# A change to a kernel

A Trainium2 kernel in raw Bass. Each change is traced through the code before it is run; then its result is given, and at the end why.

## The inputs

From the reference program:

~~~python
kernel_name = 'mk_gnn_preln_d4_gnn_r32_426ea2'
~~~

The reference program's inputs, by name, type and shape:

~~~text
x: float32 [3125, 128]
src: int32 [50000]
dst: int32 [50000]
edge_attr_64: float32 [50000, 64]
L0_gnn_W: float32 [128, 128]
L0_gnn_b: float32 [128]
L0_gnn_gamma: float32 [128]
L0_gnn_beta: float32 [128]
L1_gnn_Wq: float32 [128, 128]
L1_gnn_bq: float32 [128]
L1_gnn_Wk: float32 [128, 128]
L1_gnn_bk: float32 [128]
L1_gnn_Wv: float32 [128, 128]
L1_gnn_bv: float32 [128]
L1_gnn_We: float32 [64, 128]
L1_gnn_Wskip: float32 [128, 128]
L1_gnn_bskip: float32 [128]
L1_gnn_g1: float32 [128]
L1_gnn_b1: float32 [128]
L1_gnn_g2: float32 [128]
L1_gnn_b2: float32 [128]
L1_gnn_Wf1: float32 [128, 512]
L1_gnn_bf1: float32 [512]
L1_gnn_Wf2: float32 [512, 128]
L1_gnn_bf2: float32 [128]
L2_gnn_fc1_w: float32 [384, 128]
L2_gnn_attn_l1: float32 [3, 128]
L2_gnn_attn_r1: float32 [3, 128]
L2_gnn_res1_w: float32 [384, 128]
L2_gnn_bias1: float32 [3, 128]
L2_gnn_fc2_w: float32 [128, 384]
L2_gnn_attn_l2: float32 [1, 128]
L2_gnn_attn_r2: float32 [1, 128]
L2_gnn_res2_w: float32 [128, 384]
L2_gnn_bias2: float32 [1, 128]
L3_gnn_Wl0: float32 [128, 128]
L3_gnn_Wr0: float32 [128, 128]
L3_gnn_b0: float32 [128]
L3_gnn_g0: float32 [128]
L3_gnn_be0: float32 [128]
L3_gnn_rm0: float32 [128]
L3_gnn_rv0: float32 [128]
L3_gnn_Wl1: float32 [128, 128]
L3_gnn_Wr1: float32 [128, 128]
L3_gnn_b1: float32 [128]
L3_gnn_g1: float32 [128]
L3_gnn_be1: float32 [128]
L3_gnn_rm1: float32 [128]
L3_gnn_rv1: float32 [128]
~~~

## The kernel

This version passes the check below. Parts that the changes do not touch are left out, as marked.

~~~python
from contextlib import ExitStack
import concourse.bass as bass
import numpy as np
from concourse import mybir
F32 = mybir.dt.float32
BF16 = mybir.dt.bfloat16
I32 = mybir.dt.int32
ALU = mybir.AluOpType
ACT = mybir.ActivationFunctionType
AX_X = mybir.AxisListType.X
P = 128
N, E, D, ED = 3125, 50000, 128, 64
NT = -(-N // P)
NP = NT * P
TURN = 4
TURNS = [(t, min(t + TURN, NT)) for t in range(0, NT, TURN)]
# ... lines 17 to 32 left out
DG = 4
NGRP = -(-N // DG)
STEPS = CH + NGRP - 2
HALF = NGRP // 2
KEYS = NT * DG
BATCH = 8
# ... lines 39 to 46 stand in the diff
RB = 8
PIECES = NT // HI
XW = 3 * D + 2
# ... lines 50 to 57 stand in the diff
class Count:
    def __init__(self, sem, passes, n):
        self.sem = sem
        self.base = {p: n * i for i, p in enumerate(passes)}
    def at(self, p, i, back=0):
        return self.base[p] + i - back + 1
class RingSignal:
    def __init__(self, sems, passes, dmas=1, n=NG):
        self.sems, self.ring, self.each = sems, len(sems), 16 * dmas
        self.base, self.total = {}, [0] * len(sems)
        for p in passes:
            self.base[p] = list(self.total)
            for g in range(n):
                self.total[g % self.ring] += self.each
    def of(self, r):
        return self.sems[r % self.ring]
    def at(self, p, g, before=0):
        return (g // self.ring + 1 - before) * self.each + self.base[p][g % self.ring]
class Steps:
    def __init__(self, names, base, turns=1):
        assert len(set(names)) == len(names), names
        self.base, self.n = base, len(names)
        self.index = {name: i for i, name in enumerate(names)}
        self.end = base + turns * self.n
    def at(self, name, turn=0):
        return self.base + self.index[name] + turn * self.n
def ticks(stages):
    for i in range(-2, NPR + 2):
        for what, per, off in stages:
# ... lines 87 to 91 left out
        self.sem, self.n, self.place, self.seq = sem, 0, {}, {}
# ... lines 93 to 101 left out
    def at(self, stage, name, j=NJ - 1):
        return self.place[stage, name, j]
# ... lines 104 to 107 left out
def gnn_stack_kernel(nc, out, x, src, dst, edge_attr_64, **w):
    ctx = ExitStack()
    with ctx:
        def sb(name, shape, dt=F32):
            return ctx.enter_context(nc.sbuf_tensor(name, shape, dt))
        def sem(name):
            return ctx.enter_context(nc.semaphore(name))
# ... lines 115 to 125 left out
        adj_hbm = hbm("adj_hbm", [NC, P, KEYS * P], BF16)
# ... lines 127 to 144 left out
        vdeg = sb("vdeg", [P, NC, DG], BF16)
# ... lines 146 to 170 left out
        a1 = sb("a1", [P, 2, H2])
# ... lines 172 to 190 left out
        step_i = sb("step_i", [P, 3, NC], I32)
        step_f = sb("step_f", [P, 3, NC])
        grp_row = sb("grp_row", [P, max(b - a for a, b in SPAN)])
        er_all = {"gat1": sb("er_all1", [P, NT, H2]), "gat2": sb("er_all2", [P, NT, 2])}
        def carve(t, items, start=0):
            at, got = start, {}
            for k, (parts, dims, dt) in items.items():
                n = int(np.prod(dims)) * (2 if dt == BF16 else 4) // 4
                v = t[0:parts, at:at + n]
                v = v if dt == F32 else v.bitcast(dt)
                letters = "abcd"[:len(dims)]
                got[k] = v.rearrange(f"p ({' '.join(letters)}) -> p {' '.join(letters)}", **dict(zip(letters, dims)))
                at += n
            return got
        arena = sb("arena", [P, 29476])
# ... lines 206 to 235 left out
        neg_b = place(22525, P, 2, H2, TURN * P)
        pos_b = place(25597, P, 2, H2, TURN * P)
# ... lines 238 to 252 left out
        adj_v = 2 * KEYS * P // 2
        xs0 = carve(arena, {"xs": (P, (NT, XW), BF16)}, adj_v)["xs"]
        vrow_at = adj_v + NT * XW // 2
# ... lines 256 to 261 stand in the diff
        look = carve(arena, {"cmp": (P, (NC, CH - 1), F32), "val_i": (P, (CH,), I32), "val_f": (P, (CH,), F32),
                             }, 8000)
        cmp, val_i, val_f = (look[k] for k in ("cmp", "val_i", "val_f"))
        work = carve(arena, {"iota_rep": (P, (P, BATCH), BF16), "lo_t": (P, (NC, P), BF16), "key_t": (P, (NC, P), BF16),
                             "hot_e": (P, (3, P, BATCH), BF16), "hot_k": (P, (3, KEYS, BATCH), BF16),
                             "dst_row": (P, (UNROLL, GC, P), I32)}, work_at)
# ... lines 268 to 270 left out
        hist_at = work_at + P * BATCH // 2 + NC * P
        hists = carve(arena, {"hot_lo": (P, (2, P, WIDE), BF16), "hot_hi": (P, (2, NT, WIDE), BF16)}, hist_at)
        hot_lo, hot_hi = hists["hot_lo"], hists["hot_hi"]
        agg_t = carve(arena, {"agg_t": (P, (NP,), F32)})["agg_t"]
        ring_at = 25 * (D + 1) + 7
# ... lines 276 to 286 stand in the diff
        sel_of = {"gcn": sel_early, "sage1": sel_late, "sage2": sel_late}
        xs_of = {"gcn": xs0, "sage1": xs1, "sage2": xs1}
        prep = carve(agg, {k: (CQ, (QA, P), dt) for k, dt in (("src_r", I32), ("dst_r", I32), ("prev_r", I32),
# ... lines 290 to 299 left out
        by_block = carve(h_sb[:, :, :].rearrange("p t c -> p (t c)"), {
# ... lines 301 to 304 left out
        by_node = carve(scratch, {k: (P, (NP,), F32) for k in ("nodes", "held", "run")})
        nodes, held, run = (by_node[k] for k in ("nodes", "held", "run"))
        ps = ctx.enter_context(nc.psum_tensor("ps", [P, 8 * BANK], F32))
        def bank(b, n=1):
            return ps[:, b * BANK:(b + n) * BANK]
# ... lines 310 to 326 left out
        same_out = RingSignal([sem(f"same_out{i}") for i in range(4)], ("gcn",))
        dst_row_in = RingSignal([sem(f"dst_row_in{i}") for i in range(4)], ("gcn",))
# ... lines 329 to 339 left out
        built = sem("built")
        adj_done = sem("adj_done")
        adj_out = [sem(f"adj_out{i}") for i in range(2)]
# ... lines 343 to 349 stand in the diff
        attr_t_done = Count(sem("attr_t_done"), ("attn",), NG)
        attr_sb_done = Count(sem("attr_sb_done"), ("attn",), NG)
        e_done = Count(sem("e_done"), ("attn",), NG)
# ... lines 353 to 369 left out
        col_ps, col_ex, col_done, col_back, col_out = (sem(f"col_{k}") for k in ("ps", "ex", "done", "back", "out"))
# ... lines 371 to 378 left out
        pe_o, act_o, dve_o, pool_o = (Order(sem(f"node_{e}")) for e in ("pe", "act", "dve", "pool"))
# ... lines 380 to 425 left out
        in_c, s_in = own_chain("s_in", ["ps", "by_dl", "tiny", "read", "cum_ps", "tot", "cum", "max", "scan", "ex", "last"])
# ... lines 427 to 470 left out
        def _(sp):
# ... lines 472 to 534 left out
            assert loads[0] == LOADED, loads
# ... lines 536 to 551 left out
                    sp.wait_ge(same_done.sem, same_done.at("gcn", g, UNROLL))
# ... lines 553 to 555 left out
            def store_same(g):
                r = g % UNROLL
                sp.wait_ge(same_done.sem, same_done.at("gcn", g))
                sp.dma_start(same_hbm[g:g + 1].rearrange("g p (k c) -> (g p) k c", k=GC), same_b[:, r, :, :])\
# ... lines 560 to 566 stand in the diff
                sp.dma_start(flat[at].rearrange("p (a n) -> p a n", n=wide),
                             zrow[:, 0:wide].rearrange("p (a n) -> p a n", a=1).to_broadcast([P, n // wide, wide]))\
                  .then_inc(s_zero, 16)
# ... lines 570 to 575 left out
            for g in range(NG):
# ... lines 577 to 584 left out
                if kept < NC - 1 and g == ((kept + 1) * PER + 3) * 2 // 3:
# ... lines 586 to 592 left out
            for r in range(2):
                sp.wait_ge(adj_out[r], 16 * (NC // 2))
# ... lines 595 to 652 left out
                sp.wait_ge(dve_o.sem, dve_o.at("gcn", "tab", j))
# ... lines 654 to 661 left out
            for j in range(NJ):
                sp.wait_ge(feat_out, TURNS[j][1])
                store_row(node_rows(row_tab["gat2"], j), tiles(tab_gat1, j))
# ... lines 665 to 678 stand in the diff
            for j in range(NJ):
                t0, t1 = TURNS[j]
                sp.wait_ge(dve_o.sem, dve_o.at("sage2", "yx", j))
                if t1 * P <= N:
                    load(out[t0 * P:t1 * P, :].rearrange("(t p) n -> p t n", p=P), x_sb[:, t0:t1, :])
                else:
                    assert t1 - t0 == 1
                    load(out[full:N, :], x_sb[0:N - full, t0, :])
            landed()
        @block.gpsimd
        def _(pool):
# ... lines 690 to 697 left out
            g.memset(upper[:, :], 1.0)
            g.memset(eps_c[:, :], EPS)
            g.memset(pad_i[:, 0:1], -1)
# ... lines 701 to 707 stand in the diff
             .then_inc(s_steps, 1)
            pool.wait_ge(s_steps, c.at("pads"))
            g.affine_select(out=ident[:, :], in_=ident[:, :], compare_op=ALU.not_equal, fill=1.0, base=0,
                            pattern=[[-1, P]], channel_multiplier=1)
            g.affine_select(out=upper[:, :], in_=upper[:, :], compare_op=ALU.is_ge, fill=0.0, base=0,
                            pattern=[[1, P]], channel_multiplier=-1).then_inc(s_steps, 1)
            pool.wait_ge(s_steps, c.at("sort_in"))
            unsorted_pool = pool.value_load(unsorted_i[0:1, 0:1], min_val=0, max_val=EP)
            with pool.If(unsorted_pool > 0):
# ... lines 717 to 725 left out
                g.iota(run[:, :].bitcast(I32), pattern=[[1, NP]], base=0, channel_multiplier=0).then_inc(s_sort_pool, 1)
# ... lines 727 to 766 left out
            g.memset(xs0[:, :, 3 * D:XW], 1.0).then_inc(s_small, 1)
# ... lines 768 to 791 left out
                pool.wait_ge(dve_o.sem, dve_o.at("gcn", "skp", j))
# ... lines 793 to 837 left out
        def _(act):
            a = nc.scalar
            def copy(o, i):
                return a.activation(o, i, ACT.Copy)
# ... lines 842 to 873 left out
            copy(w2[:, :, D:D + 2], bank(1)[:, 400:406].rearrange("p (h l) -> p h l", l=2)).then_inc(s_wts, 1)
# ... lines 875 to 888 left out
            copy(lo_t[:, :, :].rearrange("p c s -> p (c s)"), ps[:, 0:NC * P]).then_inc(keys_t, 1)
            act.wait_ge(keys_ps, 2)
            copy(key_t[:, :, :].rearrange("p c s -> p (c s)"), ps[:, 3 * BANK:3 * BANK + NC * P]).then_inc(keys_t, 1)
            def hi(j):
                act.wait_ge(dve_o.sem, dve_o.at("n0", "hn", j))
                copy(split_of(j, 0), tiles(hn, j)).then_inc(act_o.sem, 1)
            def mid(j):
                act.wait_ge(dve_o.sem, dve_o.at("n0", "r1", j))
                copy(split_of(j, 1), tiles(hn, j)).then_inc(act_o.sem, 1)
            act.wait_ge(s_brk, BRKS)
            for b in range(NB):
                ch, at = b // PER, b % PER * BATCH
                act.wait_ge(built, b + 1)
# ... lines 902 to 908 stand in the diff
                    step, j = act_o.seq["n0"][b]
                    (hi if step == "hi" else mid)(j)
                if b == NB // 2:
                    act.wait_ge(s_bn, bn_c.at("sd"))
                    a.activation(bn_a[:, :, :], bn_a[:, :, :], ACT.Sqrt).then_inc(s_bn, 1)
            act.wait_ge(adj_out[0], 16 * (NC // 2))
            def pick(i):
                for dl in range(DG):
                    act.wait_ge(picked, i * 2 * DG + dl + 1)
                    copy(agg_t[:, dl:HALF * DG:DG], bank(dl)[:, 0:HALF]).then_inc(agg_done, 1)
            def edge_pass(p):
# ... lines 920 to 926 left out
                def attr_sb(g):
# ... lines 928 to 930 left out
                    copy(at_t[:, g % 2, :], bank(0)[0:ED, :]).then_inc(attr_sb_done.sem, 1)
                def keep_max(i):
                    act.wait_ge(max_done.sem, max_done.at(p, i))
                    copy(edge_m[0:PB * heads, i, :], mx[0:PB * heads, i % 2, ::P - 1]).then_inc(kept_done.sem, 1)
# ... lines 935 to 947 left out
                def same_f32(g):
# ... lines 949 to 951 left out
                    copy(same_f[:, g % RB, :, :], same_b[:, g % UNROLL, :, :]).then_inc(same_f_done.sem, 1)
                def evac(g):
# ... lines 954 to 957 left out
                    copy(o_b[:, g % 2, 0:GC * W].rearrange("p (k c) -> p k c", k=GC), s).then_inc(evac_done.sem, 1)
# ... lines 959 to 972 left out
                def out_rows(ch):
                    act.wait_ge(col_back, col_at(p, ch))
                    b = bank(ch % 2)[0:CQ, :]
                    if ch == 0:
                        copy(r_rows[:, :, heads * nc_:W], b[:, 0:QA * heads].rearrange("t (a h) -> t a h", a=QA)).then_inc(col_out, 1)
                    else:
                        copy(r_rows[:, :, (ch - 1) * P:ch * P], b.rearrange("t (a c) -> t a c", a=QA)).then_inc(col_out, 1)
                for ch in range(1, col_chunks(p) + 1):
# ... lines 981 to 983 left out
                    copy(ex_sb[:, :, :], bank(4, 4).rearrange("p (a c) -> p a c", a=4)[:, :, 0:CH]).then_inc(col_ex, 1)
                    out_rows(ch - 1)
                out_rows(col_chunks(p))
            def deviation(stage, k, after):
                def step(j):
                    t0, t1 = TURNS[j]
                    act.wait_ge(dve_o.sem, dve_o.at(stage, after, j))
                    a.activation(sd[:, k, t0:t1], mv[:, k, t0:t1, 1], ACT.Sqrt, bias=eps_c[:, :]).then_inc(act_o.sem, 1)
# ... lines 992 to 999 left out
            def turned(stage, after, o, b):
                def step(j):
                    act.wait_ge(pe_o.sem, pe_o.at(stage, after, j))
                    copy(o(j), bank(b(j))[:, 0:count(j) * P]).then_inc(act_o.sem, 1)
                return step
            pick(0)
            act.wait_ge(s_in, in_c.at("ex"))
            a.activation(norm[:, 1, :], norm[:, 1, :], ACT.Sqrt).then_inc(s_norm, 1)
            act.wait_ge(s_load, LOADED)
            def scl(j):
                if j == 0:
                    act.wait_ge(adj_out[1], 16 * (NC // 2))
                    act.wait_ge(s_norm, norm_c.end + 1)
                act.wait_ge(pe_o.sem, pe_o.at("gcn", "lin", j))
# ... lines 1014 to 1028 left out
            in_turns(act_o, "attn", sda=deviation("attn", 0, "aga"), sdb=deviation("attn", 1, "agb"),
# ... lines 1030 to 1034 left out
                     g0=gelu(0), g1=gelu(1), g2=gelu(2), g3=gelu(3))
# ... lines 1036 to 1058 left out
            def high(stage, after_eng, after):
                def step(j):
                    act.wait_ge(after_eng.sem, after_eng.at(stage, after, j))
                    copy(xs1[:, TURNS[j][0]:TURNS[j][1], 0, :], tiles(h_sb, j)).then_inc(act_o.sem, 1)
                return step
            def middle(stage):
                def step(j):
                    act.wait_ge(dve_o.sem, dve_o.at(stage, "r1", j))
                    copy(xs1[:, TURNS[j][0]:TURNS[j][1], 1, :], tiles(part2, j)).then_inc(act_o.sem, 1)
# ... lines 1068 to 1085 left out
        def _(pe):
            mm = nc.tensor.matmul
            c = chains["prep"]
            pe.wait_ge(s_steps, c.at("look_ps"))
            mm(ps[0:1, 0:1], falls[:, :], ones[0:CQ, 0:1], start=True, stop=True).then_inc(s_steps, 1)
# ... lines 1091 to 1120 left out
            for h in range(H2):
                for l in range(2):
                    mm(ps[:, 400 + l * H2 + h:400 + l * H2 + h + 1], raw[:, h, :], a1[:, l, h:h + 1],
                       start=True, stop=True)
                i = mm(ps[:, BANK + 400 + 2 * h:BANK + 400 + 2 * h + 2], raw[:, 6 + h, :], a2[:, :], start=True, stop=True)
            i.then_inc(s_wts, 1)
            for turn in range(HTURNS):
                slot, n = turn % 2, min(WIDE, CH - turn * WIDE)
                pe.wait_ge(s_hot, turn + 1)
                for k in range(n):
                    i = mm(bank(7)[:, 0:NT], hot_lo[:, slot, :, k], hot_hi[:, slot, :, k],
# ... lines 1132 to 1142 left out
            def spmm(ch, dl):
                n = ch * DG + dl
                pe.wait_ge(adj_done, min(NB, (ch + 1) * PER))
                if n == 0:
                    pe.wait_ge(dve_o.sem, dve_o.at("n0", "r2"))
                    pe.wait_ge(s_small, 2)
# ... lines 1149 to 1156 stand in the diff
                pe.wait_ge(hot_done, b + 1)
                if b >= 2:
                    pe.wait_ge(adj_done, b - 1)
                for e in range(BATCH):
                    at = (b % 2 * 2 + e // 4) * BANK + e % 4 * KEYS
                    i = mm(ps[:, at:at + KEYS], hot_e[:, b % 3, :, e], hot_k[:, b % 3, :, e], start=True, stop=True)
                i.then_inc(built, 1)
                if b >= PER and b % 4 == 3:
                    spmm(b // PER - 1, b % PER // 4)
            def degrees(ch):
                for half in range(2):
                    a0, a1 = max(SPAN[ch][0], half * HALF), min(SPAN[ch][1], (half + 1) * HALF)
                    if a0 < a1:
                        off = SPAN_AT[ch] - SPAN[ch][0]
                        g0 = half * HALF
                        i = mm(bank(2 + half)[0:DG, a0 - g0:a1 - g0], vdeg[:, ch, :], sel_b[:, off + a0:off + a1],
                               start=ch == DEG_FROM[half], stop=ch == DEG_TO[half], skip_group_check=True)
# ... lines 1174 to 1189 stand in the diff
                    m = min(P, NGRP * DG - t * P)
                    i = mm(bank(7)[0:m, t:t + 1], by_dl[:, :, :].rearrange("d g e -> d (g e)")[:, t * P:t * P + m],
                           ones[0:DG, 0:1], start=True, stop=True)
                i.then_inc(s_in, 1)
            def in_sums():
                pe.wait_ge(s_in, in_c.at("cum_ps"))
                mm(bank(6)[:, 0:NT], upper[:, :], deg[:, 1, :], start=True, stop=True)
# ... lines 1197 to 1203 stand in the diff
                            pe.wait_ge(s_in, in_c.at("tiny"))
                        if i == 0 and (half, dl) == (1, 0):
                            in_degrees()
                        if i == 0 and (half, dl) == (1, 1):
                            in_sums()
                        if i == 0 and (half, dl) == (1, 2):
                            pe.wait_ge(s_in, in_c.at("max"))
                        g0, g1 = half * HALF, (half + 1) * HALF
                        use = [ch for ch in range(NC) if SPAN[ch][0] < g1 and SPAN[ch][1] > g0]
# ... lines 1213 to 1238 stand in the diff
                heads, cols, _ = WEIGHTED[p]
                kh = PB * heads
                n_er = starts[p].shape[1]
# ... lines 1242 to 1257 left out
                def edge_terms(g):
# ... lines 1259 to 1261 left out
                    for k in range(GC):
                        i = mm(bank((1, 6)[g % 2])[:, k * D:(k + 1) * D], at_t[:, g % 2, k * P:(k + 1) * P], w_e[:, :],
# ... lines 1264 to 1312 left out
                def spread_cols(ch):
# ... lines 1314 to 1316 left out
                    else:
# ... lines 1318 to 1323 left out
                        for e in range(4):
                            if p == "attn":
                                lhs = spread[:, :]
                            else:
                                lhs = bc(ident[0:heads, ch - 1:ch], [heads, P])
# ... lines 1329 to 1391 left out
            pe.wait_ge(dve_o.sem, dve_o.at("gcn", "skp"))
# ... lines 1393 to 1435 left out
            def feat(j):
                of_dve("gat1", "elu")(j)
                for k, t in enumerate(range(*TURNS[j])):
                    if t >= 2:
                        pe.wait_ge(feat_out, t - 1)
                    for h in range(H2):
                        i = mm(bank(6 + t % 2)[:, 0:2 * D + 2], part(pos_b[:, j % 2, h, :], k), w2[:, h, :],
# ... lines 1443 to 1446 left out
            for i, p in enumerate(("sage1", "sage2")):
                stream(i)
                pick(1 + i, p)
                def node_lin(name, after, lhs, b, rhs, freed):
                    def step(j):
                        after(j)
                        freed(j)
                        for k, t in enumerate(range(*TURNS[j])):
                            m = mm(part(bank(b), k), lhs(j, k, t), rhs, start=True, stop=True)
# ... lines 1456 to 1463 left out
        def _(dve):
            v = nc.vector
            tt, ts, stt = v.tensor_tensor, v.tensor_scalar, v.scalar_tensor_tensor
            for t in (src_r, dst_r, prev_r):
                v.memset(t[96:CQ, QA - 1, :], NP - 1)
            v.memset(prev_r[0:1, 0, 0:1], -1).then_inc(s_ends, 1)
            dve.wait_ge(s_steps, chains["prep"].at("iota_f"))
# ... lines 1471 to 1476 stand in the diff
            dve.wait_ge(s_steps, c.at("look_lt"))
            tt(brk_r[:, :, :], dst_r[:, :, :], prev_r[:, :, :], ALU.is_lt).then_inc(s_steps, 1)
            dve.wait_ge(s_steps, c.at("look_sum"))
# ... lines 1480 to 1485 left out
            with dve.If(unsorted_dve > 0):
# ... lines 1487 to 1490 left out
                with dve.Fori(0, CH) as i:
                    stt(held[:, :], nodes[:, :], dst_kf[:, bass.ds(i, 1)], held[:, :], ALU.is_equal, ALU.add)\
# ... lines 1493 to 1502 left out
            with dve.If(unsorted_dve > 0):
# ... lines 1504 to 1521 left out
                ts(rank_i[:, 1, :], rank[:, :], float(P), None, ALU.add).then_inc(s_sort_dve, 1)
                dve.wait_ge(s_sort_dve, 3 * CH + 6)
                ts(rank_i[:, 2, :], rank_i[:, 0, :], P - 1, None, ALU.bitwise_xor).then_inc(s_sort_dve, 1)
# ... lines 1525 to 1535 left out
            ts(part_i[:, 1, :], src_i[:, :], 7, None, ALU.logical_shift_right).then_inc(s_bits, 1)
# ... lines 1537 to 1539 left out
            ts(val_i[:, :], val_i[:, :], 2, None, ALU.logical_shift_right).then_inc(step_cmp, 1)
# ... lines 1541 to 1550 left out
            ts(step_i[:, 2, :], step_f[:, 1, :], 1.0, None, ALU.add).then_inc(step_idx, 1)
# ... lines 1552 to 1556 left out
            ts(brk_r[:, :, :], brk_r[:, :, :], -BIG, None, ALU.mult).then_inc(s_bits, 1)
# ... lines 1558 to 1579 left out
            ts(norm[:, 0, :], deg[:, 0, :], 1.0, None, ALU.max).then_inc(s_out, 1)
            dve.wait_ge(step_edges, 16 * 2 * NC)
            ts(lo_s[:, :, :].bitcast(I32), es[:, :, :], P - 1, None, ALU.bitwise_and)
            ts(key_i[:, :, :], es[:, :, :], 7, 2, ALU.logical_shift_right, ALU.logical_shift_left).then_inc(key_math, 1)
            dve.wait_ge(key_math, 1)
            v.tensor_copy(lo_s[:, :, :], lo_s[:, :, :].bitcast(I32))
            ts(es[:, :, :], ed[:, :, :], DG - 1, None, ALU.bitwise_and).then_inc(key_math, 1)
            dve.wait_ge(key_math, 2)
            tt(key_i[:, :, :], key_i[:, :, :], es[:, :, :], ALU.bitwise_or)
            ts(ed[:, :, :], ed[:, :, :], 2, None, ALU.logical_shift_right).then_inc(key_math, 1)
            dve.wait_ge(key_math, 3)
            tt(es[:, :, :].bitcast(F32), ed[:, :, :],
               bc(step_f[:, 2, :].rearrange("p (c a) -> p c a", a=1), [P, NC, P]), ALU.not_equal).then_inc(key_math, 1)
# ... lines 1593 to 1603 left out
            tt(span_m[:, 0, :], dst_fl[:, 0, :], dst_fl[:, 1, :], ALU.is_equal).then_inc(s_bnd, 1)
# ... lines 1605 to 1608 left out
            def by_node(j):
# ... lines 1610 to 1613 left out
                t0, t1 = TURNS[j]
                tt(tiles(hn, j), tiles(h_sb, j),
                   bc(norm[:, 0, t0:t1].rearrange("p (k c) -> p k c", c=1), [P, count(j), D]), ALU.mult).then_inc(dve_o.sem, 1)
# ... lines 1617 to 1639 left out
            split = [({"hn": by_node, "r1": rest, "r2": lowest}[name], j) for name, j in dve_o.seq["n0"]]
            in_loop = {b: [] for b in range(NB)}
            for k, step in enumerate(split[2:]):
                in_loop[2 + k * 16 // (len(split) - 2)].append(step)
            in_loop[NB // 2 - 4].append((bn_step, "var"))
            for k, name in enumerate(("rs", "a", "b1", "b2", "b3")):
                in_loop[NB // 2 + 4 + 2 * k].append((bn_step, name))
            def hot_steps(b):
                if b >= 3:
                    dve.wait_ge(built, b - 2)
                at = b * BATCH
                lo = lo_t[:, at // P, at % P:at % P + BATCH]
                key = key_t[:, at // P, at % P:at % P + BATCH]
                tt(hot_e[:, b % 3, :, :], iota_rep[:, :, :], bc(lo.rearrange("p (a s) -> p a s", a=1), [P, P, BATCH]),
                   ALU.is_equal)
                tt(hot_k[:, b % 3, :, :], iota_rep[:, 0:KEYS, :],
                   bc(key.rearrange("p (a s) -> p a s", a=1), [P, KEYS, BATCH]), ALU.is_equal).then_inc(hot_done, 1)
            def same(g):
# ... lines 1658 to 1660 left out
                    dve.wait_ge(same_out.of(r), same_out.at("gcn", g, 1))
                tt(same_b[:, r, :, :], dst_row[:, r, :, ::-1],
                   bc(dst_i[:, g * GC:(g + 1) * GC].rearrange("p (k c) -> p k c", c=1), [P, GC, P]), ALU.is_equal)\
# ... lines 1664 to 1677 stand in the diff
                i.then_inc(sel_done, 1)
            def pick(i):
                for dl in range(DG):
                    dve.wait_ge(picked, i * 2 * DG + DG + dl + 1)
                    v.tensor_copy(agg_t[:, HALF * DG + dl:NGRP * DG:DG], bank(4 + dl)[:, 0:HALF]).then_inc(agg_done, 1)
            dve.wait_ge(s_bnd, bnd_c.end)
            ts(span_m[:, 2:4, :], span_m[:, 0:2, :], -1.0, BIG, ALU.add, ALU.mult)
            v.tensor_copy(spread[:, :].rearrange("h (g c) -> h g c", c=C1),
                          bc(ident[0:H1, 0:H1].rearrange("h (g c) -> h g c", c=1), [H1, H1, C1]))
            for ch in range(NC):
                i = ts(step_f[:, 1, ch:ch + 1], step_f[:, 2, ch:ch + 1], float(-SPAN[ch][0]), None, ALU.add)
# ... lines 1689 to 1692 left out
            done = 0
            for b in range(NB):
# ... lines 1695 to 1699 left out
                if b >= PER + 5 and b % 4 == 1:
                    v_row(done)
                    done += 1
# ... lines 1703 to 1709 stand in the diff
            for half in range(2):
                i = tt(by_dl[:, half * HALF:(half + 1) * HALF, :],
                       bc(bank(2 + half)[0:DG, 0:HALF].rearrange("d (g e) -> d g e", e=1), [DG, HALF, DG]),
                       bc(ident[0:DG, 0:DG].rearrange("d (g e) -> d g e", g=1), [DG, HALF, DG]), ALU.mult)
            i.then_inc(s_in, 1)
            m = NGRP * DG - (NT - 1) * P
            dve.wait_ge(s_in, in_c.at("read"))
            v.tensor_copy(deg[:, 1, 0:NT - 1], bank(7)[:, 0:NT - 1])
            v.tensor_copy(deg[0:m, 1, NT - 1:NT], bank(7)[0:m, NT - 1:NT]).then_inc(s_in, 1)
            dve.wait_ge(s_in, in_c.at("tot"))
            v.tensor_copy(tot[:, :], bank(6)[:, 32:32 + NT]).then_inc(s_in, 1)
            v.tensor_copy(cum[:, :], bank(6)[:, 0:NT]).then_inc(s_in, 1)
            ts(norm[:, 1, :], deg[:, 1, :], 1.0, None, ALU.max).then_inc(s_in, 1)
            dve.wait_ge(s_in, in_c.at("scan"))
            v.tensor_tensor_scan(tot_x[:, :], ones[:, 0:NT], tot[:, :], 0.0, ALU.mult, ALU.add)
            v.reciprocal(cnt_r[:, :], norm[:, 1, :]).then_inc(s_in, 1)
            dve.wait_ge(s_in, in_c.at("ex"))
            tt(tot_x[:, :], tot_x[:, :], tot[:, :], ALU.subtract).then_inc(s_in, 1)
            dve.wait_ge(s_in, in_c.at("last"))
            tt(cum[:, :], tot_x[:, :], cum[:, :], ALU.add).then_inc(s_in, 1)
            dve.wait_ge(s_in, in_c.end)
            c = idx_c
            dve.wait_ge(s_idx, c.at("nz"))
            ts(n(0), deg[:, 1, :], 0.0, None, ALU.is_gt).then_inc(s_idx, 1)
# ... lines 1734 to 1738 left out
            ts(ni(1), ni(0), P - 1, None, ALU.bitwise_xor).then_inc(s_idx, 1)
# ... lines 1740 to 1742 left out
            stt(n(2), n(2), float(-EP), n(0), ALU.add, ALU.mult).then_inc(s_idx, 1)
            dve.wait_ge(s_idx, c.at("end_i"))
            ts(n(2), n(2), float(EP), None, ALU.add).then_inc(s_idx, 1)
            dve.wait_ge(s_idx, c.at("blk_i"))
            ts(ni(2), ni(0), 7, None, ALU.logical_shift_right).then_inc(s_idx, 1)
# ... lines 1748 to 1752 left out
            stt(n(4), n(3), float(P), n(4), ALU.mult, ALU.is_ge).then_inc(s_idx, 1)
# ... lines 1754 to 1756 left out
            stt(n(3), n(3), float(EP + P), n(2), ALU.add, ALU.subtract).then_inc(s_idx, 1)
# ... lines 1758 to 1766 left out
            ts(ni(4), ni(3), P - 1, None, ALU.bitwise_xor).then_inc(s_idx, 1)
# ... lines 1768 to 1771 left out
            ts(n(6), n(6), float(EP), None, ALU.add).then_inc(s_idx, 1)
# ... lines 1773 to 1782 left out
            def edge_pass(p):
# ... lines 1784 to 1878 left out
                ts(ex_h[0:heads, :, :], ex_h[0:heads, :, :], 0.0, None, ALU.min).then_inc(span_set, 1)
# ... lines 1880 to 1918 left out
            def inverse(stage, k, after):
                def step(j):
                    t0, t1 = TURNS[j]
                    dve.wait_ge(act_o.sem, act_o.at(stage, after, j))
                    v.reciprocal(rs[:, k, t0:t1], sd[:, k, t0:t1]).then_inc(dve_o.sem, 1)
                return step
            def offset(stage, k, after):
                def step(j):
                    t0, t1 = TURNS[j]
                    dve.wait_ge(dve_o.sem, dve_o.at(stage, after, j))
                    stt(nm[:, k, t0:t1], mv[:, k, t0:t1, 0], -1.0, rs[:, k, t0:t1], ALU.mult, ALU.mult).then_inc(dve_o.sem, 1)
# ... lines 1930 to 1942 left out
                dve.wait_ge(pool_o.sem, pool_o.at("gcn", "ba", j))
# ... lines 1944 to 1954 left out
            def weighted(p):
                heads, nc_, _ = WEIGHTED[p]
                W0 = heads * nc_
                def views(j):
                    t0, t1 = TURNS[j]
# ... lines 1960 to 1963 left out
                def den(j):
                    d, _, r0, _ = views(j)
                    if j == 0 and p == "attn":
                        dve.wait_ge(pool_o.sem, pool_o.at("gcn", "bsk"))
                    dve.wait_ge(agg_in[j], agg_at(p, j))
                    ts(r0, d, 0.5, None, ALU.max).then_inc(dve_o.sem, 1)
                def recip(j):
                    dve.wait_ge(dve_o.sem, dve_o.at(p, "den", j))
                    t0, t1 = TURNS[j]
                    v.reciprocal(rec[:, 1, t0 * heads:t1 * heads], rec[:, 0, t0 * heads:t1 * heads]).then_inc(dve_o.sem, 1)
# ... lines 1974 to 2012 left out
            sel("sage1")
            def split1(stage, after):
                def step(j):
                    dve.wait_ge(act_o.sem, act_o.at(stage, after, j))
                    tt(tiles(part2, j), tiles(h_sb, j), xs1[:, TURNS[j][0]:TURNS[j][1], 0, :], ALU.subtract)\
                        .then_inc(dve_o.sem, 1)
                return step
            def split2(stage):
                def step(j):
                    x_j = xs1[:, TURNS[j][0]:TURNS[j][1], :, :]
# ... lines 2023 to 2025 left out
            in_turns(dve_o, "gat2", **weighted("gat2"),
# ... lines 2027 to 2030 left out
                     nma=offset("gat2", 0, "rsa"), r1=split1("gat2", "hi"), r2=split2("gat2"))
            for i, p in enumerate(("sage1", "sage2")):
# ... lines 2033 to 2040 stand in the diff
                pick(1 + i)
                def yh(j):
# ... lines 2043 to 2047 left out
                if p == "sage1":
                    def hs(j):
                        dve.wait_ge(dve_o.sem, dve_o.at(p, "yb", j))
                        ts(tiles(h_sb, j), tiles(h_sb, j), 0.0, None, ALU.max).then_inc(dve_o.sem, 1)
                    in_turns(dve_o, p, yh=yh, ya=ya, yb=yb, hs=hs, r1=split1(p, "hi"), r2=split2(p))
# ... lines 2053 to 2074 left out
~~~

## The check

Each version is built for the chip and then run in the instruction-level simulator with its race detector on. The run must end, and the outputs must be finite and agree with the reference within bounds. A version can fail by a data race, a semaphore race, a deadlock, NaN or inf, wrong values, a read of memory that it has not written, or a refusal by the build. The simulator fills memory that was never written with NaN and refuses most reads of bytes that still belong to an earlier tile.

## Change 1, to the kernel above

~~~diff
--- before.py
+++ after.py
@@ -39,8 +39,13 @@
 NB = -(-STEPS // BATCH)
 PER = P // BATCH
 NC = -(-STEPS // P)
+LAST = P // DG
+UNITS = (NC - 1) * DG + 1
+assert STEPS - (NC - 1) * P <= LAST and NB * BATCH - (NC - 1) * P <= LAST
 SPAN = [(max(0, c * P - (CH - 2)), min(NGRP, (c + 1) * P)) for c in range(NC)]
 SPAN_AT = [sum(b - a for a, b in SPAN[:c]) for c in range(NC + 1)]
+ENDW = SPAN[NC - 1][1] - SPAN[NC - 1][0]
+SEL_W = SPAN_AT[NC] + (DG - 1) * ENDW
 HI = 5
 NPR = NG // 2
 PB = 2 * GC
@@ -50,8 +55,11 @@
 FULL = E // P
 WIDE = 2 * BATCH
 HTURNS = -(-CH // WIDE)
-DEG_LATE = NC - 1
+DEG_LATE = NC - 2
 RING = 9
+PIECE = [(c, t, t + HI) for c in range(NC - 1) for t in range(0, NT, HI)] + [(NC - 1, 0, 13), (NC - 1, 13, NT)]
+NPIECE = len(PIECE)
+LANDED = [max(i for i, q in enumerate(PIECE) if q[0] == c) + 1 for c in range(NC)]
 assert NG % 2 == 0 and CH % QA == 0 and CQ <= P
 def width(name):
     return WEIGHTED[name][0] * (WEIGHTED[name][1] + 1)
@@ -256,6 +264,7 @@
         hn = carve(arena, {"hn": (P, (NT, D), F32)}, vrow_at)["hn"]
         work_at = vrow_at + NC * DG * D
         adj = carve(arena, {"adj": (P, (2, KEYS, P), BF16)})["adj"]
+        adj_end = adj[:, (NC - 1) % 2, :, :].rearrange("p k s -> p (k s)")[:, 0:KEYS * LAST]
         early_steps = carve(arena, {"es": (P, (NC, P), I32), "ed": (P, (NC, P), I32), "key_i": (P, (NC, P), I32),
                                     "lo_s": (P, (NC, P), F32)}, vrow_at)
         es, ed, key_i, lo_s = (early_steps[k] for k in ("es", "ed", "key_i", "lo_s"))
@@ -276,11 +285,11 @@
         ring = carve(arena, {"ring": (P, (RING, HI * DG * P), BF16)}, ring_at)["ring"]
         late_v = ring_at + RING * HI * DG * P // 2
         late = carve(arena, {"v_rows": (P, (NC, DG, D), F32), "xs": (P, (NT, 3, D), BF16),
-                             "sel": (P, (SPAN_AT[NC],), F32)}, late_v)
+                             "sel": (P, (SEL_W,), F32)}, late_v)
         v_late, xs1, sel_late = (late[k] for k in ("v_rows", "xs", "sel"))
         part2 = carve(arena, {"part2": (P, (NT, D), F32)}, late_v)["part2"]
         v_early = carve(arena, {"v_rows": (P, (NC, DG, D), F32)}, vrow_at)["v_rows"]
-        sels = carve(arena, {"sel": (P, (SPAN_AT[NC],), F32), "sel_b": (P, (SPAN_AT[NC],), BF16)}, work_at)
+        sels = carve(arena, {"sel": (P, (SEL_W,), F32), "sel_b": (P, (SPAN_AT[NC],), BF16)}, work_at)
         sel_early, sel_b = sels["sel"], sels["sel_b"]
         by_dl = place(3200, DG, NGRP, DG)
         v_of = {"gcn": v_early, "sage1": v_late, "sage2": v_late}
@@ -343,7 +352,7 @@
         adj_in = [sem(f"adj_in{i}") for i in range(RING)]
         spmm_done = sem("spmm_done")
         v_done = sem("v_done")
-        sel_done = sem("sel_done")
+        sel_done, sel_zero = sem("sel_done"), sem("sel_zero")
         picked = sem("picked")
         agg_done = sem("agg_done")
         s_zero = sem("s_zero")
@@ -560,7 +569,11 @@
                   .then_inc(same_out.of(r), 16)
             def store_adj(ch):
                 sp.wait_ge(adj_done, min(NB, (ch + 1) * PER))
-                sp.dma_start(adj_hbm[ch], adj[:, ch % 2, :, :].rearrange("p k s -> p (k s)")).then_inc(adj_out[ch % 2], 16)
+                if ch < NC - 1:
+                    o, i = adj_hbm[ch], adj[:, ch % 2, :, :].rearrange("p k s -> p (k s)")
+                else:
+                    o, i = adj_hbm[ch, :, 0:KEYS * LAST], adj_end
+                sp.dma_start(o, i).then_inc(adj_out[ch % 2], 16)
             def zeros(t, parts, at, wide):
                 n = EP * t.shape[1] // P // parts
                 flat = t[0:EP, :].rearrange("(b p e) c -> b p (e c)", b=parts, p=P)
@@ -665,14 +678,12 @@
                 store_row(node_rows(er_tab["gat2"], j), tiles(er_all["gat2"], j))
             edge_pass("gat2")
             def load_adj(i):
-                def piece(n):
-                    if i or n >= RING:
-                        sp.wait_ge(spmm_done, NC * DG + i * NC * PIECES + n - RING + 1)
-                    sp.dma_start(ring[:, (i * NC * PIECES + n) % RING, :],
-                                 adj_hbm[n // PIECES, :, n % PIECES * HI * DG * P:(n % PIECES + 1) * HI * DG * P])\
-                      .then_inc(adj_in[(i * NC * PIECES + n) % RING], 16)
-                for n in range(NC * PIECES):
-                    piece(n)
+                for n, (ch, t0, t1) in enumerate(PIECE):
+                    u, step = i * NPIECE + n, (DG * P if ch < NC - 1 else P)
+                    if u >= RING:
+                        sp.wait_ge(spmm_done, UNITS + u - RING + 1)
+                    sp.dma_start(ring[:, u % RING, 0:(t1 - t0) * step], adj_hbm[ch, :, t0 * step:t1 * step])\
+                      .then_inc(adj_in[u % RING], 16)
             sp.wait_ge(s_steps, chains["x_gat2"].end)
             load_adj(0)
             load_adj(1)
@@ -701,7 +712,8 @@
             g.memset(pad_i[:, 1:2], NP - 1).then_inc(s_setup, 1)
             g.iota(node_i[:, :], pattern=[[P, NT]], base=0, channel_multiplier=1)
             g.iota(iota_i[:, :], pattern=[[1, P]], base=0, channel_multiplier=0)
-            g.iota(step_i[:, 0, :], pattern=[[P, NC]], base=0, channel_multiplier=1)
+            g.iota(step_i[:, 0, 0:NC - 1], pattern=[[P, NC - 1]], base=0, channel_multiplier=1)
+            g.iota(step_i[:, 0, NC - 1:NC], pattern=[[0, 1]], base=(NC - 1) * P, channel_multiplier=1)
             g.iota(block_i[:, :], pattern=[[1, CH]], base=1, channel_multiplier=0)
             g.memset(span_m[:, 1, :], 0.0)
             g.iota(grp_row[:, :].bitcast(I32), pattern=[[1, grp_row.shape[1]]], base=0, channel_multiplier=0)\
@@ -902,7 +914,11 @@
                 if b % PER == 0 and ch >= 2:
                     act.wait_ge(spmm_done, (ch - 1) * DG)
                     act.wait_ge(adj_out[ch % 2], 16 * (ch // 2))
-                copy(adj[:, ch % 2, :, at:at + BATCH].rearrange("p k (s e) -> p k s e", s=2),
+                if ch < NC - 1:
+                    o = adj[:, ch % 2, :, at:at + BATCH]
+                else:
+                    o = adj_end.rearrange("p (k s) -> p k s", s=LAST)[:, :, at:at + BATCH]
+                copy(o.rearrange("p k (s e) -> p k s e", s=2),
                      bank(b % 2 * 2, 2).rearrange("p (s c) -> p s c", s=2)[:, :, 0:BATCH // 2 * KEYS]
                      .rearrange("p s (e k) -> p k s e", k=KEYS)).then_inc(adj_done, 1)
                 if b < len(act_o.seq["n0"]):
@@ -1149,8 +1165,8 @@
                 if n >= 4:
                     pe.wait_ge(v_done, n - 3)
                 for t in range(NT):
-                    i = mm(bank(4 + n % 4)[:, 0:3 * D + 1], adj[:, ch % 2, t * DG + dl, :],
-                           xs0[:, t, 0:3 * D + 1], start=t == 0, stop=t == NT - 1)
+                    lhs = adj[:, ch % 2, t * DG + dl, :] if ch < NC - 1 else adj_end[:, t * P:(t + 1) * P]
+                    i = mm(bank(4 + n % 4)[:, 0:3 * D + 1], lhs, xs0[:, t, 0:3 * D + 1], start=t == 0, stop=t == NT - 1)
                 i.then_inc(spmm_done, 1)
             pe.wait_ge(keys_t, 2)
             for b in range(NB):
@@ -1174,16 +1190,18 @@
                 return i
             DEG_FROM = [min(c for c in range(NC) if SPAN[c][0] < (h + 1) * HALF and SPAN[c][1] > h * HALF) for h in range(2)]
             DEG_TO = [max(c for c in range(NC) if SPAN[c][0] < (h + 1) * HALF and SPAN[c][1] > h * HALF) for h in range(2)]
-            for n in range((NB // PER - 1) * DG + NB % PER // 4, NC * DG):
-                if n == NC * DG - 1:
+            for n in range((NB // PER - 1) * DG + NB % PER // 4, UNITS):
+                if n == UNITS - 1:
                     pe.wait_ge(sel_done, 1)
                     pe.wait_ge(adj_done, NB)
                     pe.wait_ge(v_done, DEG_LATE * DG)
                     for ch in range(DEG_LATE):
                         degrees(ch)
                 spmm(n // DG, n % DG)
-            pe.wait_ge(v_done, NC * DG)
-            degrees(NC - 1).then_inc(s_in, 1)
+            pe.wait_ge(v_done, UNITS)
+            for ch in range(DEG_LATE, NC):
+                i = degrees(ch)
+            i.then_inc(s_in, 1)
             def in_degrees():
                 pe.wait_ge(s_in, in_c.at("tiny"))
                 for t in range(NT):
@@ -1197,7 +1215,7 @@
                 mm(bank(6)[:, 32:32 + NT], ones[:, :], deg[:, 1, :], start=True, stop=True).then_inc(s_in, 1)
             def pick(i, p):
                 pe.wait_ge(sel_done, i + 1)
-                pe.wait_ge(v_done, [NC * DG, NC * DG + NC, NC * DG + 2 * NC][i])
+                pe.wait_ge(v_done, [UNITS, UNITS + NC, UNITS + 2 * NC][i])
                 for half in range(2):
                     for dl in range(DG):
                         if i == 0 and (half, dl) == (0, 2):
@@ -1213,26 +1231,27 @@
                         for ch in use:
                             a0, a1 = max(SPAN[ch][0], g0), min(SPAN[ch][1], g1)
                             off = SPAN_AT[ch] - SPAN[ch][0]
-                            i_ = mm(bank(half * 4 + dl)[:, a0 - g0:a1 - g0], v_of[p][:, ch, dl, :],
+                            if ch == NC - 1:
+                                off += dl * ENDW
+                            i_ = mm(bank(half * 4 + dl)[:, a0 - g0:a1 - g0], v_of[p][:, ch, dl if ch < NC - 1 else 0, :],
                                     sel_of[p][:, off + a0:off + a1], start=ch == use[0], stop=ch == use[-1],
                                     skip_group_check=True)
                         i_.then_inc(picked, 1)
                 pe.wait_ge(agg_done, (i + 1) * 2 * DG)
             def stream(i):
-                for n in range(NC * PIECES):
-                    u = i * NC * PIECES + n
-                    ch = n // PIECES
+                for n, (ch, t0, t1) in enumerate(PIECE):
+                    u = i * NPIECE + n
                     pe.wait_ge(adj_in[u % RING], 16 * (u // RING + 1))
                     if ch == 0:
                         stage = "gat2" if i == 0 else "sage1"
-                        pe.wait_ge(dve_o.sem, dve_o.at(stage, "r2", ((n + 1) * HI - 1) // TURN))
-                    if n % PIECES == 0 and ch >= 2:
-                        pe.wait_ge(v_done, NC * DG + i * NC + ch - 1)
-                    for t in range(HI):
-                        for dl in range(DG):
-                            h = n % PIECES * HI + t
-                            m = mm(bank(ch % 2 * 4 + dl)[:, 0:3 * D], ring[:, u % RING, (t * DG + dl) * P:(t * DG + dl + 1) * P],
-                                   xs1[:, h, :, :].rearrange("p s c -> p (s c)"), start=h == 0, stop=h == NT - 1)
+                        pe.wait_ge(dve_o.sem, dve_o.at(stage, "r2", (t1 - 1) // TURN))
+                    if t0 == 0 and ch >= 2:
+                        pe.wait_ge(v_done, UNITS + i * NC + ch - 1)
+                    for t in range(t0, t1):
+                        for dl in range(DG if ch < NC - 1 else 1):
+                            at = ((t - t0) * DG + dl if ch < NC - 1 else t - t0) * P
+                            m = mm(bank(ch % 2 * 4 + dl)[:, 0:3 * D], ring[:, u % RING, at:at + P],
+                                   xs1[:, t, :, :].rearrange("p s c -> p (s c)"), start=t == 0, stop=t == NT - 1)
                     m.then_inc(spmm_done, 1)
             def edge_pass(p):
                 W = width(p)
@@ -1471,6 +1490,10 @@
             v.tensor_copy(iota_row[:, :], iota_i[:, :])
             v.tensor_copy(iota_rep[:, :, :], bc(iota_i[:, :].rearrange("p (i a) -> p i a", a=1), [P, P, BATCH]))
             v.tensor_copy(step_f[:, 0, :], step_i[:, 0, :])
+            for d in range(1, DG):
+                ts(step_f[d * LAST:(d + 1) * LAST, 0, NC - 1:NC], step_i[d * LAST:(d + 1) * LAST, 0, NC - 1:NC],
+                   float(-d * LAST), None, ALU.add)
+            v.memset(vdeg[:, NC - 1, :], 0.0)
             v.tensor_copy(grp_row[:, :], grp_row[:, :].bitcast(I32)).then_inc(s_steps, 1)
             dve.wait_ge(s_edge_r, EDGE_R)
             c = chains["prep"]
@@ -1664,14 +1687,27 @@
                     .then_inc(same_done.sem, 1)
             def v_row(n):
                 dve.wait_ge(spmm_done, n + 1)
-                v.tensor_copy(vdeg[:, n // DG, n % DG:n % DG + 1], bank(4 + n % 4)[:, 3 * D:3 * D + 1])
+                if n < UNITS - 1:
+                    v.tensor_copy(vdeg[:, n // DG, n % DG:n % DG + 1], bank(4 + n % 4)[:, 3 * D:3 * D + 1])
+                else:
+                    for d in range(DG):
+                        rows_d = slice(d * LAST, (d + 1) * LAST)
+                        v.tensor_copy(vdeg[rows_d, NC - 1, d:d + 1], bank(4 + n % 4)[rows_d, 3 * D:3 * D + 1])
                 v.reduce_sum(v_early[:, n // DG, n % DG, :],
                              bank(4 + n % 4)[:, 0:3 * D].rearrange("p (s c) -> p c s", s=3), axis=AX_X).then_inc(v_done, 1)
             def sel(p):
+                v.memset(sel_of[p][:, SPAN_AT[NC - 1]:SEL_W], 0.0).then_inc(sel_zero, 1)
                 for ch in range(NC):
                     g0, g1 = SPAN[ch]
-                    i = ts(sel_of[p][:, SPAN_AT[ch]:SPAN_AT[ch + 1]], grp_row[:, 0:g1 - g0], step_f[:, 1, ch:ch + 1], None,
-                           ALU.is_equal)
+                    if ch < NC - 1:
+                        i = ts(sel_of[p][:, SPAN_AT[ch]:SPAN_AT[ch + 1]], grp_row[:, 0:g1 - g0], step_f[:, 1, ch:ch + 1],
+                               None, ALU.is_equal)
+                    else:
+                        dve.wait_ge(sel_zero, 1 if p == "gcn" else 2)
+                        for d in range(DG):
+                            rows_d, at = slice(d * LAST, (d + 1) * LAST), SPAN_AT[ch] + d * ENDW
+                            i = ts(sel_of[p][rows_d, at:at + ENDW], grp_row[rows_d, 0:ENDW], step_f[rows_d, 1, ch:ch + 1],
+                                   None, ALU.is_equal)
                     if p == "gcn":
                         i = ts(sel_b[:, SPAN_AT[ch]:SPAN_AT[ch + 1]], grp_row[:, 0:g1 - g0], step_f[:, 1, ch:ch + 1], None,
                                ALU.is_equal)
@@ -1703,7 +1739,7 @@
             dve.wait_ge(key_math, 5)
             dve.wait_ge(built, NB)
             sel("gcn")
-            for k in range(done, NC * DG):
+            for k in range(done, UNITS):
                 v_row(k)
             dve.wait_ge(adj_out[0], 16 * (NC // 2))
             dve.wait_ge(s_in, in_c.at("by_dl"))
@@ -2033,8 +2069,8 @@
                 if i == 1:
                     dve.sem_inc(sel_done, 1)
                 for ch in range(NC):
-                    dve.wait_ge(spmm_done, NC * DG + (i * NC + ch + 1) * PIECES)
-                    for dl in range(DG):
+                    dve.wait_ge(spmm_done, UNITS + i * NPIECE + LANDED[ch])
+                    for dl in range(DG if ch < NC - 1 else 1):
                         k = v.reduce_sum(v_late[:, ch, dl, :],
                                          bank(ch % 2 * 4 + dl)[:, 0:3 * D].rearrange("p (s c) -> p c s", s=3), axis=AX_X)
                     k.then_inc(v_done, 1)
~~~

### Trace

1. Hunks in order.
- Constants: `LAST`, `UNITS`, `ENDW`, `SEL_W`, `PIECE`, `NPIECE`, `LANDED`; `DEG_LATE` becomes `NC - 2`.
- `adj_end`: view of `adj` slot 1. `sel` carves widen to `SEL_W`. New semaphore `sel_zero`.
- `store_adj` and `load_adj`: short last chunk.
- Pool: iota of `step_i` split in two.
- ACT: packed copy for chunk 9. PE: `spmm`, degree order, `pick`, `stream`.
- DVE: three `ts` into `step_f`, memset of `vdeg`, `v_row`, `sel`, unit counts.

2. Numbers. NT=25, NGRP=782, HALF=391, KEYS=100. Four 128-column parts in a 512-column bank imply QA=4; CH must cover 391 blocks and divide by 4, so CH=392. STEPS=1172, NC=10, NB=147, LAST=32, UNITS=37. The assertion sees 20 and 24, both at most 32. Chunk widths are 128, 256, 384, 512, 518, 518, 404, 276, 148, 20. They sum to 3164, so ENDW=20 and SEL_W=3224.

3. Packed adjacency. `adj_end` has 3200 bf16 columns, index key*32+slot. `adj_end[:, t * P:(t + 1) * P]` takes keys 4t to 4t+3, so the output row is dl*32+slot. Batches 144, 145 and 146 fill slots 0 to 23. Are slots 24 to 31 unwritten? They hold chunk 7's bytes, which are finite counts. Their rows stand for steps 1176 to 1183, and such surplus steps existed before.

4. WAR on that slot. At b=144 ACT waits `spmm_done` 32 and `adj_out[1]` 64. Spmm 0 to 31 covers chunks 0 to 7, and stores 1, 3, 5, 7 make 64. The fifth store meets the later wait of 80. Only columns 0 to 3199 of HBM chunk 9 are stored, and only those are loaded.

5. Unit loop. The tail starts at (9-1)*4+0=32 and ends at 36. Inside the batch loop, b=143 issues unit 31. DVE rows at b=21, 25, ..., 145 number 32, so `v_done` reaches 32 before `sel("gcn")`. At n=36 PE waits `sel_done` 1, `adj_done` 147, `v_done` 32; none depends on unit 36. Its bank guard is `v_done` 33, raised from unit 32, which is already issued. No cycle arises there.

6. Degrees. Chunks 0 to 7 come before unit 36, then 8 and 9 after `v_done` 37. Half 0 ends at chunk 6; half 1 runs from 3 to 9. Start and stop still fall on first and last, with one increment on `s_in`. `vdeg[:, 9, :]` is zero except for column d on rows 32d to 32d+31, so every row of `sel_b` may match without mixing groups. The memset precedes these copies by many semaphore waits, starting with `look_lt`.

7. Selection. `sel` columns SPAN_AT[9]+20d are set on quadrant d only. `pick` reads `off += dl * ENDW` with `v_of[..., 0, :]`, which selects row dl*32+s for dl. This is correct. The memset touches 3144 to 3223, and then `dve.wait_ge(sel_zero, 1 if p == "gcn" else 2)` orders the WAW with the following `ts`. Increments total 1 and 2 for the two printed calls.

8. Space. adj_v=12800, vrow_at=17625, work_at=22745. Early `sel` ends at 25969 and `sel_b` at 27551. late_v=3232+11520=14752; late sel starts at 24672 and ends at 27896, below 29476. The extra 60 floats lie within a `pos_b` range already overlapped. The retiring waits before `sel("sage1")` and other placements are left out. Early overwrites of the hot buffers follow `built, NB`.

9. Stream. PIECE has 45+2=47 entries; LANDED is 5, 10, ..., 45, 47. u=0 uses ring 0 with wait 16. u=9 loads after `spmm_done` 38, the first piece's increment. u=46 uses ring 1, wait 16*6. u=93, the last of the second pass, uses ring 3, wait 16*11. A 13-tile piece takes 1664 of 2560 columns. Chunk 2 waits `v_done` 38, the release of chunk 0. In the first pass DVE waits 37+5 first and 37+47 last. `pick` waits are 37, 47, 57. All agree.

10. New step rows. Values for chunk 9 become 1152+p%32. Rows 0 to 23 still feed the batches, and the rest repeat them for selection. The split iota gives the same integers. Partition starts 32, 64, 96 are quadrant starts.

11. Order of those writes. `v.tensor_copy(step_f[:, 0, :], step_i[:, 0, :])` writes all partitions and all ten columns. The next DVE instruction, `ts(step_f[d * LAST:(d + 1) * LAST, 0, NC - 1:NC], ...)`, rewrites column 9 of rows 32 to 63. No increment or wait stands between. Does reading `step_i` avoid the trouble? It removes the RAW only; the WAW on `step_f` stays. The s_steps increment comes later, on `grp_row`, so it orders readers and not these two writers.

12. Does the engine order them? The Trainium skill's page on VectorE says the DRAIN is no data-visibility fence and shows same-engine reads going stale with no semaphore. It also models an instruction whose output starts in another quadrant as held until earlier ones finish. By that model silicon would land d=1 correctly, but the page calls it a model. Whether the race detector counts it is not stated. The printed code fences its dependent DVE pairs with semaphores, for instance `key_math` and the new `sel_zero`, the latter for this very kind of WAW.

13. Weighing. Index arithmetic, thresholds, banks and space close on the printed lines. The exposed place is the unfenced double write of `step_f[:, 0, 9]`, present on every schedule if same-engine WAW is tracked. It is met in the preparation phase, before any later use. The forecast is a data race there; a pass remains possible if the detector takes DVE writes as ordered.

Verdict before the run: it fails with a data race (chance of passing: 47 in 100).

### Result

The version failed with a data race.

~~~text
RaceCondition: Single-core race (core 0)
WRITE(step_f) without proper synchronization with prior op WRITE(step_f) which is DVE instruction #7, but this WRITE is only synchronized with DVE instructions through #0.
Prior Instruction I-23713 : DVE TensorCopy out=[dt.float32@step_f_set:[[30, 128], [1, 10]]] in=[dt.int32@step_i_set:[[30, 128], [1, 10]]] 
Current Instruction I-23714 : DVE TensorScalarPtr out=[dt.float32@step_f_set+969:[[30, 32], [1, 1]]] in=[dt.int32@step_i_set+969:[[30, 32], [1, 1]], -32] op0=AluOpType.add reverse0=False op1=AluOpType.bypass reverse1=False apply_transpose=False is_tensor_scalar_addr=False is_scalar_tensor_tensor=False is_tensor_tensor_scan=False negate_second_output=False 
~~~

## Trying a fix

Steps 11 and 12 of the trace already found this fault. DVE instruction #7, I-23713, copies all of `step_f[:, 0, :]`, and I-23714 is the d=1 `ts`: offset 969 is 32*30+9, column 9 of partition 32. A repair must fence the pair or make the writes disjoint; disjoint DVE writes need no semaphore.

~~~diff
--- before.py
+++ after.py
@@ -1490,6 +1490,6 @@
             v.tensor_copy(iota_row[:, :], iota_i[:, :])
             v.tensor_copy(iota_rep[:, :, :], bc(iota_i[:, :].rearrange("p (i a) -> p i a", a=1), [P, P, BATCH]))
-            v.tensor_copy(step_f[:, 0, :], step_i[:, 0, :])
-            for d in range(1, DG):
+            v.tensor_copy(step_f[:, 0, 0:NC - 1], step_i[:, 0, 0:NC - 1])
+            for d in range(DG):
                 ts(step_f[d * LAST:(d + 1) * LAST, 0, NC - 1:NC], step_i[d * LAST:(d + 1) * LAST, 0, NC - 1:NC],
                    float(-d * LAST), None, ALU.add)
~~~

The copy now writes columns 0 to 8 and four `ts` write column 9 on separate quadrants, the first adding 0, so no two of these writes meet and every element is still written before the `grp_row` increment. No count or space total changes. The memsets of `vdeg` and `sel` are fenced from their later writes. What remains is that the race hid a later fault, in the left-out step lookup or the overlapping arena views; a pass is more likely. Chance of passing: 77 in 100.

The patched version passed the check.

The run passed, so the patched version is clean of races in the simulator and its outputs agree with the reference; it was not run on a chip. The patch cures the fault: column 9 of `step_f[:, 0, :]` now has one writer per quadrant and no wait is added. It gives up no part of the change and costs one more `ts`, with d=0 adding 0. The printed code shows no other place to mend.

## Why change 1 failed

The deciding rule comes from the message: two DVE writes to the same bytes need synchronization even on one engine. Before the change the copy was the only writer of these bytes in this group, so there was nothing to order.

On a chip (not run), the Trainium skill's VectorE page models an instruction whose output starts in another quadrant than the last output as held until all earlier Vector instructions finish. The copy starts in quadrant 0 and the d=1, 2, 3 writes in quadrants 1, 2, 3, so by that model each waits and the values land correctly. Only the checker objects, as far as that model holds.

The trace in hindsight. The forecast was right and reached the real pair. Step 11 decided it, by noting that `step_i` as source removes only the read-after-write and that the increment on `grp_row` comes too late to separate the two writers. The result settles step 12's open doubt: the detector does track a same-engine double write.

One side remark in step 10 is false: "Rows 0 to 23 still feed the batches, and the rest repeat them". Rows 24 to 31 hold 1176 to 1183; only rows 32 to 127 repeat, and they repeat rows 0 to 31.

Step 8 leaves the waits before `sel("sage1")` and other placements to lines left out. The patched version keeps that layout and passed in the simulator.

To carry over. When a change adds a DVE write to bytes that an earlier DVE instruction also writes, check write against write as well as read against write: either a wait or an explicit drain separates the two, or their byte ranges must be disjoint.
